# A change to a kernel

A Trainium2 kernel in Tile for eight cores. Each change is traced through the code before it is run; then its result is given, and at the end why.

## The inputs

From the reference program:

~~~python
kernel_name = 'mk_recurrent_d1_jaxref_r8_b968c3'
_drawn_inputs = setup_float32
def setup_float32(seed: int=0):
    np.random.seed(seed)
    _w = jnp.asarray
    def _L0_attn_setup():
        import jax, jax.numpy as jnp
        import numpy as np
        H, P, N, DM = (32, 64, 64, 128)
        DI = H * P
        TH = H * (N // 2)
        DPROJ = 2 * DI + 2 * N + H + TH + H
        def _rms(x, w, eps=1e-05):
            return x * jax.lax.rsqrt(jnp.mean(x * x, -1, keepdims=True) + eps) * w
        key = jax.random.key(0)
        ks = jax.random.split(key, 5)
        return {'u': jax.random.normal(ks[0], (2, 256, DM), jnp.float32), 'in_proj_w': jax.random.normal(ks[1], (DPROJ, DM), jnp.float32) * (1.0 / np.sqrt(DM)), 'dt_bias': jax.random.normal(ks[2], (H,), jnp.float32), 'A_log': jnp.log(jax.random.uniform(ks[3], (H,), jnp.float32, 1.0, 16.0)), 'D': jnp.ones((H,), jnp.float32), 'B_norm_w': jnp.ones((N,), jnp.float32), 'C_norm_w': jnp.ones((N,), jnp.float32), 'B_bias': jnp.ones((H, N), jnp.float32), 'C_bias': jnp.ones((H, N), jnp.float32), 'norm_w': jnp.ones((DI,), jnp.float32), 'out_proj_w': jax.random.normal(ks[4], (DM, DI), jnp.float32) * (1.0 / np.sqrt(DI))}
    _L0_attn_in = _L0_attn_setup()
    def _L0_ffn_setup():
        import jax, jax.numpy as jnp
        import numpy as np
        FP8_E4M3_MAX = 448.0
        def fake_quant_fp8(t):
            amax = jnp.max(jnp.abs(t))
            scale = FP8_E4M3_MAX / jnp.maximum(amax, 1e-12)
            q = (t * scale).astype(jnp.float8_e4m3fn).astype(jnp.float32)
            return q / scale
        key = jax.random.key(0)
        k1, k2, k3 = jax.random.split(key, 3)
        d_in, d_out = (128, 128)
        x = jax.random.normal(k1, (4, 1024, d_in), dtype=jnp.float32)
        weight = jax.random.normal(k2, (d_out, d_in), dtype=jnp.float32) * (1.0 / np.sqrt(d_in))
        bias = jax.random.normal(k3, (d_out,), dtype=jnp.float32) * 0.01
        return {'x': x, 'weight': weight, 'bias': bias}
    _L0_ffn_in = _L0_ffn_setup()
    _d = {'L0_attn_u': _L0_attn_in['u'], 'L0_attn_in_proj_w': _L0_attn_in['in_proj_w'], 'L0_attn_dt_bias': _L0_attn_in['dt_bias'], 'L0_attn_A_log': _L0_attn_in['A_log'], 'L0_attn_D': _L0_attn_in['D'], 'L0_attn_B_norm_w': _L0_attn_in['B_norm_w'], 'L0_attn_C_norm_w': _L0_attn_in['C_norm_w'], 'L0_attn_B_bias': _L0_attn_in['B_bias'], 'L0_attn_C_bias': _L0_attn_in['C_bias'], 'L0_attn_norm_w': _L0_attn_in['norm_w'], 'L0_attn_out_proj_w': _L0_attn_in['out_proj_w'], 'L0_ffn_weight': _L0_ffn_in['weight'], 'L0_ffn_bias': _L0_ffn_in['bias']}
    _x0 = _d['L0_attn_u']
    _d['L0_attn_u'] = jax.random.normal(jax.random.fold_in(jax.random.key(0), 1), (4, 1024, 128), dtype=_x0.dtype)
    del _x0
    return _d
def setup_float32(seed=0):
    import zlib
    import numpy as np
    out = dict(_drawn_inputs(seed))
    spreads = {'L0_attn_D': (1.0, 0.6),
     'L0_attn_B_norm_w': (1.0, 0.6),
     'L0_attn_C_norm_w': (1.0, 0.6),
     'L0_attn_B_bias': (1.0, 0.6),
     'L0_attn_C_bias': (1.0, 0.6),
     'L0_attn_norm_w': (1.0, 0.2)}
    factors = {'L0_ffn_bias': 8.0}
    for name, (base, spread) in spreads.items():
        noise = np.random.default_rng([zlib.crc32(name.encode()), seed]).standard_normal(out[name].shape)
        drawn = base * np.exp(spread * noise) if base else spread * noise
        out[name] = jnp.asarray(drawn.astype(out[name].dtype))
    for name, factor in factors.items():
        out[name] = (out[name] * factor).astype(out[name].dtype)
    return out
def setup_inputs():
    return {k: jnp.asarray(v).astype(jnp.bfloat16) for k, v in setup_float32(0).items()}
~~~

## The kernel

This version passes the check below. Parts that the changes do not touch are left out, as marked.

~~~python
from contextlib import ExitStack
import numpy as np
import ml_dtypes
from concourse import mybir
import concourse.bass as bass
F = mybir.dt.float32
H = mybir.dt.bfloat16
H16 = mybir.dt.float16
I32 = mybir.dt.int32
A = mybir.AluOpType
AF = mybir.ActivationFunctionType
X = mybir.AxisListType.X
NCH = 8
# ... lines 14 to 26 left out
def _tables():
    bf = ml_dtypes.bfloat16
# ... lines 29 to 42 left out
    tb = np.concatenate([eye, um, z.reshape(128, 512), np.tile(neg, (1, 4)), sel.reshape(128, 512)], 1).astype(bf)
# ... lines 44 to 55 left out
    return tb, tf, rl.reshape(128, 10 * 512).astype(bf)
def kernel(tc, ins, outs):
    nc = tc.nc
    V, S, G, T = nc.vector, nc.scalar, nc.gpsimd, nc.tensor
    u = ins["L0_attn_u"]
    W = ins["L0_attn_in_proj_w"]
    out = outs[0]
    tb_np, tf_np, rl_np = _tables()
    pid = nc.sync.partition_id()
# ... lines 65 to 78 stand in the diff
        SILU = "silu_and_others"
        Br = [kp.tile([128, 2, 2, 512], H, name=f"Br{g}") for g in range(4)]
        Cr = [kp.tile([128, 2, 2, 512], H, name=f"Cr{g}") for g in range(4)]
        base = {}
        right = ExitStack()
        early = ExitStack()
        order = ExitStack()
        with tc.sbuf_pool(name="ka", bufs=1) as ka:
            ka1 = early.enter_context(tc.sbuf_pool(name="ka1", bufs=1, side="right"))
            xt = kp.tile([128, 8, 128], H, name="xt")
            nc.sync.dma_start(out=xt[:], in_=u[bass.ds(bt, 1), :, :].rearrange("o (c p) d -> p (o c) d", p=128))
            tb = kp.tile([128, 1792], H, name="tb")
# ... lines 91 to 94 left out
            hpi = kp.tile([128, 1], F, name="hpi")
            G.memset(hpi[:], float(np.pi / 2))
            mg = kp.tile([128, 1], F, name="mg")
            G.memset(mg[:], MAGIC)
            epst = kp.tile([128, 1], F, name="epst")
            G.memset(epst[:], 1e-5)
            ones = kp.tile([128, 512], H, name="ones")
            G.memset(ones[:], 1.0)
# ... lines 103 to 108 left out
            bcw = kp.tile([128, 1], H, name="bcw")
# ... lines 110 to 123 left out
            wx = ka.tile([128, 8, 128], H, name="wx")
            nc.sync.dma_start(out=wx[:], in_=W[bass.ds(hg * 1024 + 2048, 1024), :].rearrange("(q p) d -> p q d", p=128))
            wz = ka.tile([128, 8, 128], H, name="wz")
            nc.sync.dma_start(out=wz[:], in_=W[bass.ds(hg * 1024, 1024), :].rearrange("(q p) d -> p q d", p=128))
            RL = kp.tile([128, 10 * 512], H, name="RL")
# ... lines 129 to 133 left out
            Db = kp.tile([128, 16], H, name="Db")
            G.dma_start(out=Db[:], in_=ins["L0_attn_D"][:].partition_broadcast(128))
            fb = kp.tile([128, 128], H, name="fb")
            G.dma_start(out=fb[:], in_=ins["L0_ffn_bias"][:].partition_broadcast(128))
# ... lines 138 to 141 left out
            order.enter_context(tc.manual_schedule(engines={mybir.EngineType.Activation}))
            S.preload_act_table_set(LNEXP)
            st = ka1.tile([128, 8, 6], F, name="st")
            mv = ka1.tile([128, 8, 2], F, name="mv")
            for c in range(NCH):
                V.bn_stats(st[:, c, :], xt[:, c, :])
            for c in range(NCH):
                V.bn_aggr(mv[:, c, :], st[:, c, :])
            rstd = kp.tile([128, 8], F, name="rstd")
            S.activation(rstd[:], mv[:, :, 1], AF.Ln, bias=epst[:, 0:1])
            S.activation(rstd[:], rstd[:], AF.Exp, scale=-0.5)
            nmr = kp.tile([128, 8], F, name="nmr")
            V.scalar_tensor_tensor(nmr[:], mv[:, :, 0], -1.0, rstd[:], op0=A.mult, op1=A.mult)
            xn = ka1.tile([128, 8, 128], H, name="xn")
            for c in range(NCH):
                if c % 2 == 0:
# ... lines 158 to 171 stand in the diff
            xnT = ka.tile([128, 1026], H, name="xnT")
            G.memset(xnT[:, 1024:1026], 0.0)
            for h in range(2):
                ps = bank16()
                for i in range(4):
                    T.transpose(ps[:, i * 128:i * 128 + 128], xn[:, 4 * h + i, :], eye)
# ... lines 178 to 180 left out
            for h in range(2):
                ps = bankq()
                for c in range(4 * h):
                    T.matmul(ps[:], lhsT=xn[:, c, :], rhs=ones[:], start=(c == 0), stop=False)
                for i in range(4):
                    T.matmul(ps[:, i * 128:512], lhsT=xn[:, 4 * h + i, :], rhs=UM[:, 0:512 - 128 * i],
                             start=(h == 0 and i == 0), stop=(i == 3))
                sl = slice(h * 512, h * 512 + 512)
                S.activation(chi[:, sl], ps[:], AF.Copy, scale=INV_2PI)
                V.scalar_tensor_tensor(clo[:, sl], ps[:], INV_2PI, chi[:, sl], op0=A.mult, op1=A.subtract)
            bcwf = ka.tile([128, 1], F, name="bcwf")
            G.tensor_copy(bcwf[:], bcw[:])
# ... lines 193 to 195 left out
            for h in range(2):
                ps = bank()
                pbc.append(ps)
                for i in range(4):
                    c = 4 * h + i
                    T.matmul(ps[:, i * 128:i * 128 + 128], lhsT=xnT[:, c * 128:c * 128 + 128], rhs=wbcT[:, 0:128], start=True, stop=True)
# ... lines 202 to 206 left out
            for h in range(2):
                V.tensor_tensor(Bn[:, 4 * h:4 * h + 4].rearrange("p c x n -> p (c x) n"),
                                pbc[h][:].rearrange("p (a n) -> p a n", n=64),
                                ms[:, 4 * h:4 * h + 4, :].rearrange("p a b -> p (a b)").unsqueeze(2).to_broadcast([128, 8, 64]), op=A.mult)
            bi2 = ka1.tile([8, 2, 4, 32], H, name="bi2")
            for v in range(2):
                G.tensor_copy(bi2[:, v], bia[:, :, v * 32:v * 32 + 32])
            bcol = kp.tile([128, 2, 8], F, name="bcol")
            ps = bank16()
            for v in range(2):
                T.transpose(ps[:, v * 8:v * 8 + 8], bi2[:, v].rearrange("p m j -> p (m j)"), tb[0:8, 0:8])
            V.tensor_copy(bcol[:].rearrange("p v a -> p (v a)"), ps[:, 0:16])
            BnT = ka.tile([128, 1024], H, name="BnT")
            for h in range(2):
                ps = bank16()
                for i in range(4):
                    T.transpose(ps[:, i * 128:i * 128 + 128], Bn[:, 4 * h + i].rearrange("p x n -> p (x n)"), eye)
                V.tensor_scalar(BnT[:, h * 512:h * 512 + 512], ps[:, 0:512], bcwf[:, 0:1], None, op0=A.mult)
            for x_ in range(2):
                for v in range(2):
                    base[x_, v] = kp.tile([128, 1024], H, name=f"base{x_}{v}")
            def base_half(h):
                for x_ in range(2):
                    for v in range(2):
                        ps = bank()
                        T.matmul(ps[:], lhsT=selr[:, (2 * x_ + v) * 128:(2 * x_ + v) * 128 + 128], rhs=BnT[:, h * 512:h * 512 + 512], start=True, stop=True)
                        (S.copy if h else V.tensor_copy)(base[x_, v][:, h * 512:h * 512 + 512], ps[:])
            early.close()
            kw, kw2, kt = (right.enter_context(tc.sbuf_pool(name=n_, bufs=b_, side="right", reuse_waits="tile")) for n_, b_ in (("kw", 1), ("kw2", 2), ("kt", 5)))
            trig, red, ecs = {}, {}, {}
            def reduce_angle(g, h):
                sl = slice(h * 512, h * 512 + 512)
                ps = bankq()
                T.matmul(ps[:], lhsT=wthT[:, g * 128:g * 128 + 128], rhs=chi[:, sl], start=True, stop=False)
# ... lines 241 to 249 stand in the diff
                f, fa = red[g, h]
                t = kt.tile([128, 2, 512], H, name="trig")
                S.activation(t[:, 1, :], f[:], AF.Sin, scale=-TWO_PI)
                S.activation(t[:, 0, :], fa[:], AF.Sin, scale=-TWO_PI, bias=hpi[:, 0:1])
                trig[g, h] = t
# ... lines 255 to 275 stand in the diff
                S.copy(ec[:], ps[:])
                G.tensor_tensor(Er[g][:, h], Cr[g][:, h], ec[:].unsqueeze(1).to_broadcast([128, 2, 512]), op=A.mult)
            def angles(h):
                reduce_angle(0, h)
                reduce_angle(1, h)
                S.preload_act_table_set(SILU)
                sincos(0, h)
                reduce_angle(2, h)
                sincos(1, h)
                reduce_angle(3, h)
                sincos(2, h)
                sincos(3, h)
# ... lines 288 to 297 stand in the diff
                for j in range(4):
                    for m in range(4):
                        T.matmul(pss[m][:].rearrange("p (g t) -> p g t", g=4)[:, :, 32 * j:32 * j + 32], lhsT=zsel[32 * m:32 * m + 32, j, :],
# ... lines 301 to 307 stand in the diff
            psD = bank("psD")
            psDv = psD[:].rearrange("p (c k h) -> p c k h", k=4, h=16)
            for c in range(NCH):
                for sft in range(2):
                    T.matmul(psD[:, c * 64 + sft * 32:c * 64 + sft * 32 + 32],
                             lhsT=xnT[:, c * 128 + sft:c * 128 + sft + 128], rhs=wbcT[:, 128:160], start=True, stop=True)
            pv = psD[:].rearrange("p (a k h) -> p a k h", k=2, h=16)
            dtv = ka.tile([128, 16, 16], F, name="dtv")
            V.tensor_tensor(dtv[:], pv[:, :, 0, :], dtb[:].unsqueeze(1).to_broadcast([128, 16, 16]), op=A.add)
            na = ka.tile([128, 16, 16], F, name="na")
            V.scalar_tensor_tensor(na[:], dtv[:], -1.0, dtv[:], op0=A.mult, op1=A.min)
# ... lines 319 to 331 stand in the diff
            S.activation(lamv, el[:], AF.Exp, scale=-1.0)
            a = ka.tile([128, 8, 16], F, name="a")
            V.tensor_tensor(a[:], sp[:, :, 0, :], negA[:].unsqueeze(1).to_broadcast([128, 8, 16]), op=A.mult)
            psC = bank("psC")
            av = a[:].rearrange("p c h -> p (c h)")
            T.matmul(psC[:, 0:128], lhsT=U32, rhs=av, start=True, stop=True)
            T.matmul(psC[:, 128:256], lhsT=ones32, rhs=av, start=True, stop=True)
            beta = ka.tile([128, 8, 16], F, name="beta")
            V.tensor_scalar(beta[:], lam[:, :, 1, :], -1.0, 1.0, op0=A.mult, op1=A.add)
            V.tensor_tensor(beta[:], beta[:], sp[:, :, 1, :], op=A.mult)
            gp = ka.tile([128, 8, 16], F, name="gp")
            V.tensor_tensor(gp[:], lam[:, :, 0, :], sp[:, :, 0, :], op=A.mult)
            V.tensor_tensor(gp[:], gp[:], beta[:], op=A.add)
            V.tensor_scalar(gp[:], gp[:], 1e-19, None, op0=A.max)
            S.activation(gp[:], gp[:], AF.Ln)
# ... lines 347 to 350 left out
            V.tensor_tensor(perm(pc[:, 1]), nat(gp[:].rearrange("p c h -> p (c h)")), perm(pc[:, 0]), op=A.subtract)
            wE = kp.tile([128, 128], F, name="wE")
            V.tensor_tensor(nat(wE[:]), nat(psC[:, 128:256]), perm(pc[:, 1]), op=A.add)
            S.activation(wE[:], wE[:], AF.Exp)
            ecA = kp.tile([128, 8, 16], H, name="ecA")
            S.activation(ecA[:].rearrange("p c h -> p (c h)"), psC[:, 0:128], AF.Exp)
            dec = kp.tile([128, 8, 4], F, name="dec")
            totv = psC[:, 128:256].rearrange("p (c g m) -> p c g m", c=8, g=4)
            for m in range(4):
                S.activation(dec[32 * m:32 * m + 32], totv[32 * m:32 * m + 32, :, :, m], AF.Exp)
# ... lines 361 to 363 left out
            V.tensor_tensor(pcf, pcf, pieces[0][:], op=A.subtract)
            V.tensor_copy(pieces[1][:], pcf)
            V.tensor_tensor(pieces[2][:], pcf, pieces[1][:], op=A.subtract)
            pT = ka.tile([128, 6, 128], H, name="pT")
            ps = bank16()
            for i in range(3):
                for j in range(2):
                    T.transpose(ps[:, (2 * i + j) * 128:(2 * i + j) * 128 + 128], pieces[i][:, j, :], eye)
# ... lines 372 to 379 left out
            G.tensor_copy(bcwf[:], bcw[:])
            xq = ka.tile([128, 1024], F, name="xq")
            for c in range(NCH):
                G.tensor_scalar(xq[:, c * 128:c * 128 + 128], xt[:, c, :], rstd[:, c:c + 1], nmr[:, c:c + 1], op0=A.mult, op1=A.add)
            am = ka.tile([128, 2], F, name="am")
            V.tensor_reduce(am[:, 0:1], xq[:], axis=X, op=A.max, apply_absolute_value=True)
            V.tensor_reduce(am[:, 1:2], wf[:], axis=X, op=A.max, apply_absolute_value=True)
            amall = ka.tile([128, 8, 2], F, name="amall")
            with tc.collective(replica_groups=[list(range(8))], shared_outs=[amall[:]], sems=1) as cc:
# ... lines 389 to 399 stand in the diff
            V.tensor_scalar(am3[:], am3[:], 1e-12, None, op0=A.max)
            dg = ka.tile([2, 2], F, name="dg")
            V.tensor_scalar(dg[:], eye32[0:2, 0:2], am3[:, 0:1], None, op0=A.mult)
            T.matmul(ps[:, 256:258], lhsT=ones32[0:2, :], rhs=dg[:], start=True, stop=True)
            sc = ka.tile([128, 2], F, name="sc")
            V.reciprocal(sc[:], ps[:, 256:258])
            V.tensor_scalar(sc[:], sc[:], 448.0, None, op0=A.mult)
            isc = ka.tile([128, 1], F, name="isc")
# ... lines 408 to 441 stand in the diff
            V.tensor_tensor(kk[:], bin_[:, 0, :], bin_[:, 1, :], op=A.mult)
            kc = ka.tile([16, 1], F, name="kc")
            V.tensor_reduce(kc[:], kk[:], axis=X, op=A.add)
            kd = ka.tile([16, 16], F, name="kd")
            V.tensor_scalar(kd[:], eye32[0:16, 0:16], kc[:, 0:1], None, op0=A.mult)
            sel = ka.tile([128, 16], H, name="sel")
            V.memset(sel[:], 0.0)
            V.memset(sel[0:32], 1.0)
            pbt = []
            for v in range(2):
# ... lines 452 to 458 stand in the diff
                T.matmul(o, lhsT=BnT[:, sl], rhs=kb[:], start=True, stop=False)
                for v in range(2):
                    T.matmul(o, lhsT=pbt[v][:, sl], rhs=sel[:], start=False, stop=False)
                T.matmul(o, lhsT=ones32[0:16, :], rhs=kd[:], start=False, stop=True)
# ... lines 463 to 469 stand in the diff
                for i in range(8):
                    ps = bankq()
                    T.matmul(ps[:], lhsT=wzT[:, i * 128:i * 128 + 128], rhs=xnT[:, sl], start=True, stop=True)
                    S.activation(sz[:, i % 2, i // 2, sl], ps[:], AF.Silu)
# ... lines 474 to 504 stand in the diff
            msg = kp.tile([128, 8, 130], H, name="msg")
            mall = kc1.tile([128, 8 * 4 * 130], H, name="mall")
            def slot(p):
                c0, n = piece[p]
                o = (c0 % 4) * 8 * 130
                return mall[:, o:o + n * 8 * 130]
# ... lines 511 to 513 left out
            def weights(c):
                xd = xds[c] = kc.tile([128, 16, 64], H, name="xd")
                G.tensor_tensor(xd[:], xs[:, c], dp[:, c].unsqueeze(2).to_broadcast([128, 16, 64]), op=A.mult)
                if c < NCH - 1:
                    xw = xws[c] = kc.tile([128, 16, 64], H, name="xw")
# ... lines 519 to 525 stand in the diff
                Bt = Bts[c] = kc.tile([128, 4, 2, 128], H, name="Bt")
                S.copy(Bt[:].rearrange("p g v n -> p (g v n)"), pt[:])
            def scores(c):
                h, hs = c // 4, slice((c % 4) * 128, (c % 4) * 128 + 128)
                Sb = [bankq("Sb") for m in range(4)]
                for g in range(4):
                    for v in range(2):
                        for m in range(4):
                            T.matmul(Sb[m][:, g * 128:g * 128 + 128], lhsT=Br[g][32 * m:32 * m + 32, h, v, hs],
                                     rhs=Cr[g][32 * m:32 * m + 32, h, v, hs], start=(v == 0), stop=(v == 1))
                Mts[c] = []
                for m in range(4):
                    mt = kc.tile([128, 512], H, name=f"mt{m}")
                    V.tensor_tensor(mt[:], Sb[m][:], Es[c][m][:], op=A.mult)
                    Mts[c].append(mt)
            def states(c):
                Bt, xw = Bts[c], xws[c]
                dH = bank("dH")
                for g in range(4):
                    for v in range(2):
                        for m in range(4):
                            T.matmul(dH[32 * m:32 * m + 32, (2 * g + v) * 64:(2 * g + v) * 64 + 64], lhsT=Bt[:, g, v, 32 * m:32 * m + 32],
                                     rhs=xw[:, 4 * g + m, :], start=True, stop=True, tile_position=(0, 32 * m))
                Hd[c] = kc.tile([128, 4, 128], H, name="Hd")
                dHv = dH[:].rearrange("p (g n) -> p g n", g=4)
                if c == 0:
                    V.tensor_copy(Hd[c][:], dHv)
                else:
                    tmp = kc1.tile([128, 4, 128], F, name="tmp")
                    G.tensor_tensor(tmp[:], Hd[c - 1][:], dec[:, c, :].unsqueeze(2).to_broadcast([128, 4, 128]), op=A.mult)
                    V.tensor_tensor(Hd[c][:], dHv, tmp[:], op=A.add)
                for e in range(2):
                    S.activation(Hb[(c + 1) % 2][:, :, e, :], Hd[c][:].rearrange("p g (v n) -> p (g v) n", v=2), AF.Copy, scale=half[:, e:e + 1])
            def outputs(c):
                h, hs = c // 4, slice((c % 4) * 128, (c % 4) * 128 + 128)
                sl = slice(c * 128, c * 128 + 128)
                yg = kc.tile([128, 2, 4, 128], H, name="yg")
                y2 = kc1.tile([128, 2, 4, 128], H, name="y2")
                ygs[c] = yg, y2
                Y = [bank("Y") for k in range(2)]
                for k in range(2):
                    for g in range(4):
                        T.matmul(Y[k][:, g * 128:g * 128 + 128], lhsT=xds[c][:, 4 * g + 2 * k:4 * g + 2 * k + 2, :].rearrange("p e n -> p (e n)"),
                                 rhs=eye, start=(g == 0), stop=False)
                if c > 0:
                    for g in range(4):
                        for v in range(2):
                            for k in range(2):
                                T.matmul(Y[k][:, g * 128:g * 128 + 128],
                                         lhsT=Hb[c % 2][64 * k:64 * k + 64, 2 * g + v].rearrange("p e n -> p (e n)"),
                                         rhs=Er[g][64 * k:64 * k + 64, h, v, hs], start=False, stop=False)
                for k in range(2):
                    for g in range(4):
                        for e in range(2):
                            T.matmul(Y[k][64 * e:64 * e + 64, g * 128:g * 128 + 128], lhsT=xs[:, c, 4 * g + 2 * k + e, :],
                                     rhs=Mts[c][2 * k + e][:, g * 128:g * 128 + 128], start=False, stop=(g == 3))
                    V.tensor_tensor(yg[:, k], Y[k][:].rearrange("p (m t) -> p m t", t=128), sz[:, k, :, sl], op=A.mult)
# ... lines 583 to 589 stand in the diff
                    T.matmul(PO[:, 128:129], lhsT=y2[:, i % 2, i // 2, :], rhs=ones[:, 0:1], start=False, stop=(i == 7))
                V.tensor_tensor(msg[:, c, 0:128], PO[:, 0:128], gt[:, c, :], op=A.mult)
                V.tensor_copy(msg[:, c, 128:129], PO[:, 128:129])
                V.tensor_tensor(msg[:, c, 129:130], PO[:, 128:129], msg[:, c, 128:129], op=A.subtract)
            def exchange(c, cc):
                p = next((p for p in range(4) if sum(piece[p]) == c + 1), None)
                if p is not None:
                    c0, n = piece[p]
                    cc.remote_dma_broadcast_einops(slot(p).rearrange("p (r f) -> p r f", r=8), msg[:, c0:c0 + n, :].rearrange("p c d -> p (c d)"),
                                                   remote_sem=cc.sems[p % 2], repeat="R p f -> S p R f")
                    cc.wait_inc(cc.sems[p % 2], 16, acquire=[slot(p)])
                    last = p == 3
                    E_ = V if last else G
                    xb = kc1.tile([128, 4, n, 128], H, name="xb", tag="xb", padded_shape=[128, 4, 3, 128])
                    for b in range(4):
                        nc.sync.dma_start(out=xb[:, b], in_=u[b, 128 * c0:128 * (c0 + n), :].rearrange("(j q) d -> q j d", q=128))
                    mv_ = slot(p).rearrange("p (b e c d) -> p b e c d", b=4, e=2, c=n)
                    rt = kc1.tile([128, 4, n], F, name=f"rt{n}")
                    r2 = kc1.tile([128, 4, n, 2], F, name=f"r2{n}")
                    V.tensor_tensor(r2[:], mv_[:, :, 0, :, 128:130], mv_[:, :, 1, :, 128:130], op=A.add)
                    V.tensor_tensor(rt[:], r2[:, :, :, 0], r2[:, :, :, 1], op=A.add)
                    S.activation(rt[:], rt[:], AF.Ln, scale=1.0 / 2048.0, bias=epst[:, 0:1])
                    S.activation(rt[:], rt[:], AF.Exp, scale=-0.5)
                    ob = kc1.tile([128, 4, n, 128], H, name="ob", tag="ob", padded_shape=[128, 4, 3, 128])
                    E_.tensor_tensor(ob[:], mv_[:, :, 0, :, 0:128], mv_[:, :, 1, :, 0:128], op=A.add)
                    if last:
                        for b in range(4):
                            V.scalar_tensor_tensor(ob[:, b, 0, :], ob[:, b, 0, :], rt[:, b, 0:1], xb[:, b, 0, :], op0=A.mult, op1=A.add)
                    else:
                        for b in range(4):
                            for j in range(n):
                                S.activation(ob[:, b, j, :], ob[:, b, j, :], AF.Copy, scale=rt[:, b, j:j + 1])
                        G.tensor_tensor(ob[:], ob[:], xb[:], op=A.add)
                    for b in range(4):
                        nc.sync.dma_start(out=out[b, 128 * c0:128 * (c0 + n), :].rearrange("(j q) d -> q j d", q=128), in_=ob[:, b])
            with tc.manual_schedule(engines={pe}):
                weights(0)
                b_token_major(0)
# ... lines 628 to 653 stand in the diff
~~~

## The check

Each version is built for the chip and then run in the instruction-level simulator with its race detector on. The run must end, and the outputs must be finite and agree with the reference within bounds. A version can fail by a data race, a semaphore race, a deadlock, NaN or inf, wrong values, a read of memory that it has not written, or a refusal by the build. The simulator fills memory that was never written with NaN and refuses most reads of bytes that still belong to an earlier tile. Tile gives a tile its slot at its first write; tiles of one tag take their slots in the order in which the code first writes them, while other ready work may be reordered; a deadlock over slots is found when the kernel is built.

## Change 1, to the kernel above

~~~diff
--- before.py
+++ after.py
@@ -65,14 +65,20 @@
     hg = pid % 2
     bt = pid // 2
     with tc.sbuf_pool(name="k", bufs=1) as kp, \
-            tc.sbuf_pool(name="kE", bufs=12) as kE, \
+            tc.sbuf_pool(name="kE", bufs=8) as kE, \
+            tc.sbuf_pool(name="kA", bufs=8) as kA, \
             tc.tile_pool(name="dr", bufs=1, space=bass.MemoryType.DRAM) as dr, \
-            tc.psum_pool(name="pg", bufs=4) as pg, \
+            tc.psum_pool(name="pg", bufs=3) as pg, \
+            tc.psum_pool(name="pf", bufs=1) as pf, \
             tc.psum_pool(name="pq", bufs=4) as pq:
         def bank(name="bk"):
             return pg.tile([128, 512], F, name=name, tag="bk")
         def bank16():
             return pg.tile([128, 1024], H, name="bk16", tag="bk")
+        def bankf():
+            return pf.tile([128, 512], F, name="bf", tag="bf")
+        def bankf16():
+            return pf.tile([128, 1024], H, name="bf16", tag="bf")
         def bankq(name="bq"):
             return pq.tile([128, 512], F, name=name, tag="Sb")
         LNEXP = "natural_log_exp_and_others"
@@ -158,14 +164,14 @@
                     V.tensor_scalar(xn[:, c, :], xt[:, c, :], rstd[:, c:c + 1], nmr[:, c:c + 1], op0=A.mult, op1=A.add)
                 else:
                     S.activation(xn[:, c, :], xt[:, c, :], AF.Identity, scale=rstd[:, c:c + 1], bias=nmr[:, c:c + 1])
-            def wT(name, src_list, cols):
+            def wT(name, src_list, cols, bank16=bank16, copy=None):
                 dst = ka.tile([128, cols], H, name=name, tag="tmp1" if name == "xqT" else name)
                 ps = bank16()
                 o = 0
                 for s_, n in src_list:
                     T.transpose(ps[:, o:o + n], s_, tb[0:n, 0:n])
                     o += n
-                V.tensor_copy(dst[:], ps[:, 0:cols])
+                (copy or V.tensor_copy)(dst[:], ps[:, 0:cols])
                 return dst
             wbcT = wT("wbcT", [(wsm[:, 0, :], 128), (wsm[0:32, 1, :], 32)], 160)
             wthT = wT("wthT", [(wth[:, i, :], 128) for i in range(4)], 512)
@@ -241,9 +247,9 @@
                 T.matmul(ps[:], lhsT=wthT[:, g * 128:g * 128 + 128], rhs=clo[:, sl], start=False, stop=True)
                 rr = kw2.tile([128, 512], F, name="rr")
                 S.activation(rr[:], ps[:], AF.Identity, bias=mg[:, 0:1])
-                f = kw2.tile([128, 512], H16, name="f")
+                f = kA.tile([128, 512], H16, name="f", tag="Ec")
                 V.scalar_tensor_tensor(f[:], rr[:], MAGIC, ps[:], op0=A.subtract, op1=A.subtract)
-                fa = kw2.tile([128, 512], H16, name="fa")
+                fa = kA.tile([128, 512], H16, name="fa", tag="Ec")
                 V.tensor_scalar(fa[:].bitcast(mybir.dt.int16), f[:].bitcast(mybir.dt.int16), 0x7FFF, None, op0=A.bitwise_and)
                 red[g, h] = f, fa
             def sincos(g, h):
@@ -255,21 +261,28 @@
             def rope(g, h):
                 sl = slice(h * 512, h * 512 + 512)
                 t = trig[g, h]
-                for x_, dstp in ((0, Br), (1, Cr)):
-                    vb = kw2.tile([128, 2, 512], H, name=f"vb{x_}")
+                vb, t2 = {}, {}
+                for x_ in range(2):
+                    vb[x_] = kw2.tile([128, 2, 512], H, name=f"vb{x_}")
+                    t2[x_] = kw2.tile([128, 2, 512], H, name=f"t2{x_}")
+                for v in (1, 0):
+                    V.tensor_scalar(vb[0][:, v, :], base[0, v][:, sl], bcol[:, v, g:g + 1], None, op0=A.add)
+                G.tensor_tensor(t2[0][:, 0, :], vb[0][:, 1, :], t[:, 1, :], op=A.mult)
+                for v in range(2):
+                    V.tensor_scalar(vb[1][:, v, :], base[1, v][:, sl], bcol[:, v, 4 + g:5 + g], None, op0=A.add)
+                V.tensor_tensor(t2[0][:, 1, :], vb[0][:, 1, :], t[:, 0, :], op=A.mult)
+                for x_, dstp in ((1, Cr), (0, Br)):
+                    d = dstp[g][:, h]
+                    V.tensor_tensor(d, vb[x_][:, 0, :].unsqueeze(1).to_broadcast([128, 2, 512]), t[:], op=A.mult)
+                    if x_ == 1:
+                        for v in range(2):
+                            V.tensor_tensor(t2[1][:, v, :], vb[1][:, 1, :], t[:, 1 - v, :], op=A.mult)
                     for v in range(2):
-                        V.tensor_scalar(vb[:, v, :], base[x_, v][:, sl], bcol[:, v, x_ * 4 + g:x_ * 4 + g + 1], None, op0=A.add)
-                    t2 = kw2.tile([128, 2, 512], H, name="t2")
-                    d = dstp[g][:, h]
-                    for v in range(2):
-                        (G if x_ == 0 else V).tensor_tensor(t2[:, v, :], vb[:, 1, :], t[:, 1 - v, :], op=A.mult)
-                    V.tensor_tensor(d, vb[:, 0, :].unsqueeze(1).to_broadcast([128, 2, 512]), t[:], op=A.mult)
-                    for v in range(2):
-                        V.tensor_tensor(d[:, v, :], d[:, v, :], t2[:, v, :], op=A.add if v else A.subtract)
-            def decayed(g, h):
+                        V.tensor_tensor(d[:, v, :], d[:, v, :], t2[x_][:, v, :], op=A.add if v else A.subtract)
+            def decayed(g, h, kw, kw2):
                 ecx = kw.tile([128, 4, 4, 32], H, name="ecx")
                 G.tensor_copy(ecx[:], ecA[:, 4 * h:4 * h + 4, 4 * g:4 * g + 4].unsqueeze(3).to_broadcast([128, 4, 4, 32]))
-                ps = bank()
+                ps = bankq()
                 for i in range(4):
                     T.matmul(ps[:, i * 128:i * 128 + 128], lhsT=ecx[:, i].rearrange("p m j -> p (m j)"), rhs=eye, start=True, stop=True)
                 ec = kw2.tile([128, 512], H, name="ec")
@@ -288,10 +301,11 @@
             Er = [kp.tile([128, 2, 2, 512], H, name=f"Er{g}") for g in range(4)]
             angles(0)
             base_half(0)
-            wxT = wT("wxT", [(wx[:, i, :], 128) for i in range(8)], 1024)
+            wzT = wT("wzT", [(wz[:, i, :], 128) for i in range(8)], 1024, copy=S.copy)
+            wxT = wT("wxT", [(wx[:, i, :], 128) for i in range(8)], 1024, copy=S.copy)
             S.preload_act_table_set(LNEXP)
             Es = {}
-            def decay(c, pool=None):
+            def decay(c):
                 pss = [bankq() for m in range(4)]
                 for m in range(4):
                     T.matmul(pss[m][:], lhsT=L[32 * m:32 * m + 18, c * 128:c * 128 + 128], rhs=R[32 * m:32 * m + 18, c * 512:c * 512 + 512], start=True, stop=False)
@@ -301,7 +315,7 @@
                                  rhs=neg[32 * m:32 * m + 32], start=False, stop=(j == 3))
                 Ec = []
                 for m in range(4):
-                    e_ = (pool or kE).tile([128, 512], H, name="Ec", tag="Ec")
+                    e_ = (kA if c & 2 else kE).tile([128, 512], H, name="Ec", tag="Ec")
                     S.activation(e_[:], pss[m][:], AF.Exp)
                     Ec.append(e_)
                 Es[c] = Ec
@@ -319,13 +333,12 @@
             S.activation(na[:], na[:], AF.Exp)
             el = ka.tile([128, 16, 16], F, name="el")
             S.activation(el[:], pv[:, :, 1, :], AF.Exp, scale=-1.0)
-            l1 = ka.tile([128, 16, 16], F, name="l1")
-            S.activation(l1[:], na[:], AF.Ln, bias=1.0)
+            S.activation(na[:], na[:], AF.Ln, bias=1.0)
             negA = ka.tile([128, 16], F, name="negA")
             S.activation(negA[:], alg[:], AF.Exp)
             V.tensor_scalar(negA[:], negA[:], -1.0, None, op0=A.mult)
             sp = ka.tile([128, 8, 2, 16], F, name="sp")
-            V.scalar_tensor_tensor(sp[:].rearrange("p c k h -> p (c k) h"), dtv[:], 0.0, l1[:], op0=A.max, op1=A.add)
+            V.scalar_tensor_tensor(sp[:].rearrange("p c k h -> p (c k) h"), dtv[:], 0.0, na[:], op0=A.max, op1=A.add)
             lam = ka.tile([128, 8, 2, 16], F, name="lam")
             lamv = lam[:].rearrange("p c k h -> p (c k) h")
             S.activation(el[:], el[:], AF.Ln, bias=1.0)
@@ -389,11 +402,9 @@
                 cc.remote_dma_broadcast_einops(amall[:], am[:], remote_sem=cc.sems[0], repeat="R p f -> S p R f")
                 cc.wait_inc(cc.sems[0], 16, acquire=[amall[:]])
             base_half(1)
-            for g in range(4):
-                rope(g, 0)
             am2 = ka.tile([128, 2], F, name="am2")
             V.tensor_reduce(am2[:], amall[:].rearrange("p r f -> p f r"), axis=X, op=A.max)
-            ps = bank()
+            ps = bankf()
             T.transpose(ps[0:2, 0:128], am2[:], eye32)
             am3 = ka.tile([2, 1], F, name="am3")
             V.tensor_reduce(am3[:], ps[0:2, 0:128], axis=X, op=A.max)
@@ -408,34 +419,40 @@
             V.tensor_tensor(isc[:], sc[:, 0:1], sc[:, 1:2], op=A.mult)
             V.reciprocal(isc[:], isc[:])
             def quant(dst, src, scale, n):
-                t = ka.tile([128, n], F, name="qt")
+                t = ka.tile([128, n], F, name="qt", tag="qt")
                 E_ = G if n == 512 else V
-                E_.tensor_scalar(t[:], src, scale, None, op0=A.mult)
-                ex = ka.tile([128, n], F, name="qe")
+                if n == 512:
+                    S.activation(t[:], src, AF.Copy, scale=scale)
+                else:
+                    V.tensor_scalar(t[:], src, scale, None, op0=A.mult)
+                ex = ka.tile([128, n], F, name="qe", tag="qe")
                 V.tensor_scalar(ex[:].bitcast(I32), t[:].bitcast(I32), 0x7F800000, None, op0=A.bitwise_and)
-                E_.tensor_scalar(ex[:], ex[:], float(2.0 ** -6), float(1.5 * 2 ** 20), op0=A.max, op1=A.mult)
+                V.tensor_scalar(ex[:], ex[:], float(2.0 ** -6), float(1.5 * 2 ** 20), op0=A.max, op1=A.mult)
                 E_.tensor_tensor(t[:], t[:], ex[:], op=A.add)
                 E_.tensor_tensor(dst, t[:], ex[:], op=A.subtract)
             wq = ka.tile([128, 128], H, name="wq")
             quant(wq[:], wf[:], sc[:, 1:2], 128)
-            wqT = wT("wqT", [(wq[:], 128)], 128)
+            wqT = wT("wqT", [(wq[:], 128)], 128, bankf16)
             xqb = ka.tile([128, 1024], H, name="xqb", tag="tmp0")
             for h in range(2):
                 quant(xqb[:, h * 512:h * 512 + 512], xq[:, h * 512:h * 512 + 512], sc[:, 0:1], 512)
-            xqT = wT("xqT", [(xqb[:, i * 128:i * 128 + 128], 128) for i in range(8)], 1024)
+            xqT = wT("xqT", [(xqb[:, i * 128:i * 128 + 128], 128) for i in range(8)], 1024, bankf16)
             xs = kp.tile([128, 8, 16, 64], H, name="xs")
             def xchunk(c):
                 for i in range(2):
                     ps = bank()
                     T.matmul(ps[:], lhsT=xnT[:, c * 128:c * 128 + 128], rhs=wxT[:, i * 512:i * 512 + 512], start=True, stop=True)
                     S.copy(xs[:, c, 8 * i:8 * i + 8, :].rearrange("p h q -> p (h q)"), ps[:])
-            for c in range(5):
+            for c in range(6):
                 xchunk(c)
-            for c in range(3):
+            for c in range(2):
                 decay(c)
-                xchunk(c + 5)
+                xchunk(c + 6)
+            for g in range(4):
+                rope(g, 0)
+                decayed(g, 0, kw, kw2)
             kb = ka.tile([128, 16], H, name="kb")
-            ps = bank16()
+            ps = bankf16()
             T.transpose(ps[:, 0:16], bin_[:].rearrange("h x n -> h (x n)"), tb[0:16, 0:16])
             V.tensor_copy(kb[:], ps[:, 0:16])
             kk = ka.tile([16, 64], F, name="kk")
@@ -452,7 +469,7 @@
                 t_ = ka.tile([128, 1024], H, name=f"pb{v}", tag=f"tmp{v}")
                 G.tensor_tensor(t_[:], base[0, v][:], base[1, v][:], op=A.mult)
                 pbt.append(t_)
-            psB = bank("psB")
+            psB = bankf()
             for c in range(NCH):
                 o = psB[:, c * 16:c * 16 + 16]
                 sl = slice(c * 128, c * 128 + 128)
@@ -463,7 +480,20 @@
             dp = kp.tile([128, 8, 16], F, name="dp")
             V.tensor_tensor(dp[:].rearrange("p c h -> p (c h)"), beta[:].rearrange("p c h -> p (c h)"), psB[:, 0:128], op=A.mult)
             V.tensor_tensor(dp[:], Db[:].unsqueeze(1).to_broadcast([128, 8, 16]), dp[:], op=A.subtract)
-            wzT = wT("wzT", [(wz[:, i, :], 128) for i in range(8)], 1024)
+            gt = kp.tile([128, 8, 128], H, name="gt")
+            for h in range(2):
+                ps = bankf()
+                for i in range(4):
+                    c = 4 * h + i
+                    T.matmul(ps[:, i * 128:i * 128 + 128], lhsT=xqT[:, c * 128:c * 128 + 128], rhs=wqT[:], start=True, stop=True)
+                pre = ka.tile([128, 4, 128], F, name="pre", tag="qt")
+                V.scalar_tensor_tensor(pre[:], ps[:].rearrange("p (c d) -> p c d", d=128), isc[:, 0:1],
+                                       fb[:].unsqueeze(1).to_broadcast([128, 4, 128]), op0=A.mult, op1=A.add)
+                eg = ka.tile([128, 4, 128], F, name="eg", tag="qe")
+                S.activation(eg[:], pre[:], AF.Exp, scale=-1.0)
+                S.activation(eg[:], eg[:], AF.Ln, bias=1.0)
+                S.activation(eg[:], eg[:], AF.Exp, scale=-1.0)
+                G.tensor_tensor(gt[:, 4 * h:4 * h + 4, :], pre[:], eg[:], op=A.mult)
             sz = kp.tile([128, 2, 4, 1024], H, name="sz")
             def zhalf(h):
                 sl = slice(h * 512, h * 512 + 512)
@@ -474,31 +504,22 @@
             angles(1)
             zhalf(0)
             zhalf(1)
-            gt = kp.tile([128, 8, 128], H, name="gt")
-            for h in range(2):
-                ps = bank()
-                for i in range(4):
-                    c = 4 * h + i
-                    T.matmul(ps[:, i * 128:i * 128 + 128], lhsT=xqT[:, c * 128:c * 128 + 128], rhs=wqT[:], start=True, stop=True)
-                pre = ka.tile([128, 4, 128], F, name="pre")
-                V.scalar_tensor_tensor(pre[:], ps[:].rearrange("p (c d) -> p c d", d=128), isc[:, 0:1],
-                                       fb[:].unsqueeze(1).to_broadcast([128, 4, 128]), op0=A.mult, op1=A.add)
-                S.activation(gt[:, 4 * h:4 * h + 4, :], pre[:], AF.Silu)
             S.preload_act_table_set(LNEXP)
+            decay(2)
+            decay(3)
             order.close()
             for g in range(4):
                 rope(g, 1)
+            right.close()
             nw = ka.tile([128, 8], F, name="nw")
-            ps = bank16()
+            ps = bankf16()
             T.transpose(ps[:, 0:8], nwn[:], tb[0:8, 0:8])
             V.tensor_copy(nw[:], ps[:, 0:8])
             woT = kp.tile([128, 8, 128], H, name="woT")
-            ps = bank16()
+            ps = bankf16()
             for i in range(8):
                 T.transpose(ps[:, i * 128:i * 128 + 128], wo[:, i * 128:i * 128 + 128], eye)
             V.tensor_tensor(woT[:], ps[:].rearrange("p (q d) -> p q d", d=128), nw[:].unsqueeze(2).to_broadcast([128, 8, 128]), op=A.mult)
-            for g in range(4):
-                decayed(g, 0)
         with tc.sbuf_pool(name="kc", bufs=2, reuse_waits="tile") as kc, tc.sbuf_pool(name="kc1", bufs=1, reuse_waits="tile") as kc1:
             Hb = [kc1.tile([128, 8, 2, 64], H, name=f"Hb{i}") for i in range(2)]
             piece = [(0, 2), (2, 2), (4, 3), (7, 1)]
@@ -519,7 +540,7 @@
                     V.tensor_tensor(xw[:], xs[:, c], wE[:, c * 16:c * 16 + 16].unsqueeze(2).to_broadcast([128, 16, 64]), op=A.mult)
             def b_token_major(c):
                 h, hs = c // 4, slice((c % 4) * 128, (c % 4) * 128 + 128)
-                pt = bank16()
+                pt = bankf16()
                 for g in range(4):
                     for v in range(2):
                         T.transpose(pt[:, (2 * g + v) * 128:(2 * g + v) * 128 + 128], Br[g][:, h, v, hs], eye)
@@ -583,7 +604,7 @@
                     S.activation(y2[:, k], yg[:, k], AF.Square)
             def project(c):
                 yg, y2 = ygs[c]
-                PO = bank("PO")
+                PO = bankf()
                 for i in range(8):
                     T.matmul(PO[:, 0:128], lhsT=yg[:, i % 2, i // 2, :], rhs=woT[:, i, :], start=(i == 0), stop=False)
                 for i in range(8):
@@ -628,26 +649,30 @@
                 scores(0)
                 weights(1)
                 b_token_major(1)
-                for half_ in range(2):
-                    with tc.collective(replica_groups=[list(range(8))], shared_outs=[mall[:]], sems=2) as cc:
-                        for c in range(4 * half_, 4 * half_ + 4):
-                            if c + 1 < NCH:
-                                scores(c + 1)
-                            if c % 4 > 0:
-                                project(c - 1)
-                                exchange(c - 1, cc)
-                            if c + 1 < NCH:
-                                states(c)
-                            outputs(c)
-                            if c + 2 < NCH:
-                                weights(c + 2)
-                            if c + 2 < NCH - 1:
-                                b_token_major(c + 2)
-                            if c == 2:
-                                for g in range(4):
-                                    decayed(g, 1)
-                            if c + 3 < NCH:
-                                decay(c + 3)
-                        project(4 * half_ + 3)
-                        exchange(4 * half_ + 3, cc)
+                cc = None
+                block = ExitStack()
+                for c in range(NCH):
+                    if c + 1 < NCH:
+                        scores(c + 1)
+                    if c > 0:
+                        project(c - 1)
+                        exchange(c - 1, cc)
+                    if c % 4 == 0:
+                        block.close()
+                        cc = block.enter_context(tc.collective(replica_groups=[list(range(8))], shared_outs=[mall[:]], sems=2))
+                    if c + 1 < NCH:
+                        states(c)
+                    outputs(c)
+                    if c + 2 < NCH:
+                        weights(c + 2)
+                    if c + 2 < NCH - 1:
+                        b_token_major(c + 2)
+                    if c == 0:
+                        for g in range(4):
+                            decayed(g, 1, kc1, kc)
+                    if c < 4:
+                        decay(c + 4)
+                project(7)
+                exchange(7, cc)
+                block.close()
         right.close()
~~~

### Trace

1. Hunks in order.
   - Pools: `kE` 12→8, new `kA` of 8, `pg` 4→3 banks, new `pf` of 1 bank (tag `bf`) with `bankf`/`bankf16`.
   - `wT` takes a bank function and a copy function.
   - `f` and `fa` move from `kw2` to `kA`, tag `Ec`.
   - `rope` gets separate `vb`/`t2` per side; `decayed` takes its pools and uses `bankq`.
   - `wzT` moves earlier and both wide copies go to `S.copy`; `decay` picks `kA` or `kE` by `c & 2`.
   - `l1` is folded into `na`.
   - `rope(g, 0)` moves below; the amax `ps` goes to `bankf`.
   - `quant` uses ScalarE and tags `qt`/`qe`; `wqT`, `xqT` and the `kb` transpose use `bankf16`.
   - xchunk/decay counts change, with rope and decayed following them.
   - `psB` goes to `bankf`; `gt` moves up to just after `dp`, with banks from `bankf`.
   - `decay(2)` and `decay(3)` come late; `right.close()` is earlier; `nw`, `woT`, `pt`, `PO` use `pf`.
   - The main loop is flattened; collectives are held by an ExitStack.

2. PSUM count. `pg` 3 + `pf` 1 + `pq` 4 = 8 banks of 2 KiB each, and `[128,512]` F or `[128,1024]` H is one bank each. The 8 banks exist, so this fits.

3. `kA` slots. Does `f`/`fa` sharing tag `Ec` with decay block? `angles(0)` writes 4 × 2 = 8 tiles, filling 8 slots. `angles(1)` writes 8 more, each needing an earlier pair read by `sincos(g, 0)`, which ScalarE reached earlier. `decay(2)` and `decay(3)` need 8 after `sincos(g, 1)`. `decay(6)` at c=2 reuses `Es[2]`, whose reader `scores(2)` stands at c=1; `decay(7)` at c=3 follows `scores(3)` at c=2. This closes.

4. `kE` slots. `decay(0)` and `decay(1)` take 8. `decay(4)` at c=0 needs `Es[0]`, read by `scores(0)` before the loop. `decay(5)` at c=1 needs `Es[1]`, read at c=0. All eight chunks get a decay, since `c < 4` gives 4 to 7.

5. `trig`, `kt` with 5 buffers. Four are written by `angles(0)`; `sincos(1, 1)` needs `trig[0,0]` released by `rope(0, 0)`, which is still written before `angles(1)` and needs `base_half(0)` only. `decayed(g, 0, ...)` needs `ecA` and `Cr`, both made earlier. No cycle here.

6. `na` in place: `S.activation(na[:], na[:], AF.Ln, bias=1.0)` reads and writes the same positions with one shape, and the consumer `V.scalar_tensor_tensor(..., na[:], ...)` now names it. No stale reader of `l1` remains in the printed lines.

7. `pf` has a single slot, so every `bf` tile waits for the one before. Code order: amax `ps`, `wqT` bank, `xqT` bank, `kb` bank, `psB`, `gt` bank h=0, `gt` bank h=1, `nw`, `woT`, then `pt` and `PO`. The amax bank is read by `am3` and by the reciprocal for `sc`; `wq` needs `sc`, so `wqT` comes after it naturally. The `xqT` bank is emptied by a VectorE copy; the `kb` bank likewise.

8. `psB` next. Its group is `T.matmul(o, lhsT=BnT[:, sl], rhs=kb[:], start=True, stop=False)`, then `T.matmul(o, lhsT=pbt[v][:, sl], rhs=sel[:], ...)` for v=0,1, then the `kd` matmul. The bank frees when `V.tensor_tensor(dp[:]..., psB[:, 0:128], ...)` has read all eight chunks, so all sixteen `pbt` matmuls must run first.

9. Where does `pbt` live? `t_ = ka.tile([128, 1024], H, name=f"pb{v}", tag=f"tmp{v}")`. For v=0 the tag is `tmp0`, shared with `xqb`; `xqb` is last read by the transposes into the `xqT` bank, so that slot frees. For v=1 the tag is `tmp1`, and `wT` has `tag="tmp1" if name == "xqT" else name`. `ka` has `bufs=1`. So `pb1` cannot be written until every reader of `xqT` has finished.

10. Who reads `xqT`? The `gt` matmuls: `T.matmul(ps[:, i * 128:i * 128 + 128], lhsT=xqT[:, c * 128:c * 128 + 128], rhs=wqT[:], ...)`, for both h. They stand after `pb1` in code, so `pb1` depends on later code being scheduled first. Did that work before? Then `psB` held one of four `bk` banks, and the `wzT` transpose and the two `gt` tiles could use the other three. The eight `gt` matmuls need only `xqT`, `wqT` and a bank, so they ran, released `xqT`, and `pb1` followed.

11. After the change, does anything let `gt` go first? `ps = bankf()` for h=0 is tag `bf` with one slot, and it follows `psB` in first-write order. With `psB` holding the slot: `gt` h=0 waits for `psB` to be released; `psB` release waits for `dp`; `dp` waits for the `pbt[1]` matmuls; these wait for `pb1`; `pb1` waits for the release of `xqT`; that waits for the `gt` matmuls. The chain closes on itself.

12. Could the scheduler delay the first write of `psB` and give the bank to `gt` first? Tiles of one tag are first written in code order, so `psB` precedes both `gt` banks. Even if `psB` were held back until `pb1` is ready, `gt` would still wait behind it. The loops are fully printed, with `bufs=1` at `pf`. No order of other ready work breaks the cycle.

13. Could an earlier release of `xqT` exist, before its later readers? A tile's release depends on all its accessors, and the `gt` matmuls are accessors. If `pb1` were written earlier it would destroy data still to be read, so no such release is possible.

14. Remaining places. `quant` gives ScalarE a `[128,1]` scale from SBUF, which is legal. `pre` and `eg` use tags `qt`/`qe` with 512 fp32 per partition, the size `quant` uses at n=512. `ecx` and `ec` for h=1 come from `kc1`/`kc`, both open in the loop.

15. The collective blocks: at c=4, `project(3)` and `exchange(3, cc)` run before `block.close()`, so that piece uses the first block's semaphores, as before. At c=0 no exchange is issued, so `cc = None` is never used. A second `right.close()` on an emptied stack does nothing.

16. SBUF: `kE`+`kA` is four 1 KiB tiles more than before, `kw2` loses `f`/`fa` (4 KiB) and gains a second `t2` pair (4 KiB), `l1` and `pre` go while `eg` joins a tag. The total cannot be formed with lines left out.

17. Weighing: the `psB`–`pb1`–`xqT`–`gt` cycle is present on every schedule and is a matter of slots, so it should be found when the kernel is built. A space refusal is only a possibility. The forecast is a deadlock.

Verdict before the run: it deadlocks (chance of passing: 3 in 100).

### Result

The version deadlocked.

~~~text
concourse.bass_interp.DeadlockException: Deadlock detected!
Tile pb1_825 (needed by I-826, InstTensorTensor from kernel.py::470) is waiting for a slot of tag 'tmp1' of pool 'ka' (bufs=1); all of that tag's slots are held by xqT_574.
Tile bf_864 (needed by I-865, InstMatmult from kernel.py::488) is waiting for a slot of tag 'bf' (without tag= or offset=, a tile's tag is its name) of pool 'pf' (bufs=1); all of that tag's slots are held by bf_827.
Tile vb0_1088 (needed by I-1092, InstTensorScalarPtr from kernel.py::269) is waiting for a slot of tag 'vb0' (without tag= or offset=, a tile's tag is its name) of pool 'kw2' (bufs=2); all of that tag's slots are held by vb0_1052, vb0_1070.
Tile vb1_1090 (needed by I-1095, InstTensorScalarPtr from kernel.py::272) is waiting for a slot of tag 'vb1' (without tag= or offset=, a tile's tag is its name) of pool 'kw2' (bufs=2); all of that tag's slots are held by vb1_1054, vb1_1072.
Tile bq_938 (needed by I-939, InstMatmult from kernel.py::502) is waiting for a slot of tag 'Sb' of pool 'pq' (bufs=4); all of that tag's slots are held by bq_889, bq_898, bq_911, bq_923.
If the tiles on a line above must be live at the same time, raise bufs= for their tag or give some of them another tag.
Core 0, ins I-830, InstMatmult from kernel.py::478 deadlocked waiting for instruction I-826, InstTensorTensor from kernel.py::470 to complete in instruction I-830
Core 0, ins I-831, InstMatmult from kernel.py::479 deadlocked waiting for instruction I-830, InstMatmult from kernel.py::478 to start in instruction I-831
Core 0, ins I-832, InstMatmult from kernel.py::476 deadlocked waiting for instruction I-831, InstMatmult from kernel.py::479 to start in instruction I-832
Core 0, ins I-833, InstMatmult from kernel.py::478 deadlocked waiting for instruction I-831, InstMatmult from kernel.py::479 to start in instruction I-833
[cut]
~~~

## Trying a fix

Step 11 found it: `pb1_825` waits for `tmp1`, held by `xqT_574`, while the `gt` bank `bf_864` waits for `bf_827`, which is `psB`. `psB = bankf()` set it off. `psB` needs a bank outside `pf`; `bank` supplies one, so the `gt` matmuls can release `xqT`.

~~~diff
--- before.py
+++ after.py
@@ -470,5 +470,5 @@
                 G.tensor_tensor(t_[:], base[0, v][:], base[1, v][:], op=A.mult)
                 pbt.append(t_)
-            psB = bankf()
+            psB = bank("psB")
             for c in range(NCH):
                 o = psB[:, c * 16:c * 16 + 16]
~~~

With `psB` in `pg`, the `gt` banks follow only the emptied `kb` bank. Their matmuls free `xqT`, then `pb1`, `psB` and `dp` complete. No `bk` tile stands between `psB` and the main loop, so three banks suffice; the count stays at eight. The `vb0`, `vb1` and `Sb` lines should be consequences, since `angles(1)` follows `gt` on ScalarE. The SBUF total with left-out lines and the regrouped collectives remain risks. Chance of passing: 83 in 100.

The patched version passed the check.

The run confirms that the slot cycle is gone and that SBUF space and the regrouped collectives pass; it tested no hunk alone, and the patched version was not run on a chip. The patch cures the fault and adds no order beyond the waits for `bk` slots that `psB` now takes part in. It gives up one line of the change: `psB` again takes one of the now three `pg` banks. `pb1` still waits for the later `gt` matmuls, so a separate tag for it would be another place to mend.

## Why change 1 failed

The deciding rule is in the stated check: tiles of one tag are first written in code order, so with one `bf` slot the `gt` banks cannot pass `psB`. Before the change `psB` held one of four `bk` banks. The `gt` tiles could take others, so the backward dependence of `pb1` on later code was harmless.

On a chip. The build stops while the instructions are being ordered, so no program exists and nothing reaches a chip.

The trace in hindsight. The trace's forecast was right, and steps 9 to 11 decided it. One step has false words. Step 5 says `rope(0, 0)` "needs `base_half(0)` only": it also reads `trig[0,0]` and `bcol`, both written earlier, so the conclusion stands. Step 1 is loose where it says that `rope` gets separate `vb` tiles: `vb0` and `vb1` were separate tags before, and only `t2` is newly split, as step 16 counts it. Step 16's sum rested on left-out lines; the patched version has the same SBUF pools and tiles, so space suffices. No second fault showed.

To carry over. When tiles move into a pool with fewer slots, list that tag's tiles in code order and check that no holder's release needs something, here the slot of `tmp1`, that only work on a later tile still waiting for a slot of the same tag can give.
